# A change to a kernel

A Trainium2 kernel in Tile. Each change is traced through the code before it is run; then its result is given, and at the end why.

## The inputs

From the reference program:

~~~python
kernel_name = 'mk_adj_ffn_d4_adj_256_4dbff5'
~~~

The reference program's inputs, by name, type and shape:

~~~text
x: float32 [2708, 256]
adj: int32 [2708, 2708]
L0_gnn_Wq: float32 [128, 256]
L0_gnn_Wk: float32 [128, 256]
L0_ffn_W_fx: float32 [512, 256]
L0_ffn_b_fx: float32 [512]
L0_ffn_W_x: float32 [512, 256]
L0_ffn_b_x: float32 [512]
L0_ffn_W_slice: float32 [64, 64]
L0_ffn_b_slice: float32 [64]
L0_ffn_temperature: float32 [1, 8, 1, 1]
L0_ffn_hy_in_w: float32 [1168, 512]
L0_ffn_hy_conv_w: float32 [640, 3]
L0_ffn_hy_conv_b: float32 [640]
L0_ffn_hy_dt_bias: float32 [8]
L0_ffn_hy_A_log: float32 [8]
L0_ffn_hy_D: float32 [8]
L0_ffn_hy_fcD_w: float32 [8, 512]
L0_ffn_hy_norm_w: float32 [512]
L0_ffn_hy_out_w: float32 [512, 512]
L0_ffn_out_w: float32 [256, 512]
L0_ffn_out_b: float32 [256]
L1_gnn_W: float32 [256, 256]
L1_gnn_a1: float32 [64]
L1_gnn_a2: float32 [64]
L1_ffn_W1: float32 [256, 1024]
L1_ffn_b1: float32 [1024]
L1_ffn_Wg: float32 [1024, 8]
L1_ffn_bg: float32 [8]
L1_ffn_Wd: float32 [8, 1024, 256]
L1_ffn_bd: float32 [8, 256]
L2_gnn_W_w: float32 [256, 256]
L2_gnn_W_b: float32 [256]
L2_gnn_a: float32 [512, 1]
L2_ffn_ln1_w: float32 [256]
L2_ffn_ln2_w: float32 [256]
L2_ffn_wq: float32 [256, 256]
L2_ffn_wk: float32 [128, 256]
L2_ffn_wv: float32 [128, 256]
L2_ffn_wo: float32 [256, 256]
L2_ffn_router_w: float32 [8, 256]
L2_ffn_w1: float32 [8, 682, 256]
L2_ffn_w2: float32 [8, 256, 682]
L2_ffn_w3: float32 [8, 682, 256]
L3_gnn_W: float32 [256, 256]
L3_gnn_a: float32 [512, 1]
L3_ffn_weight: float32 [256, 256]
L3_ffn_bias: float32 [256]
~~~

## The kernel

This version passes the check below. Parts that the changes do not touch are left out, as marked.

~~~python
from contextlib import ExitStack, contextmanager, nullcontext
import concourse.bass as bass
import concourse.tile as tile
from concourse import mybir
from concourse._compat import with_exitstack
from concourse.masks import make_identity, make_lower_triangular, make_upper_triangular
F32 = mybir.dt.float32
I32 = mybir.dt.int32
U8 = mybir.dt.uint8
AF = mybir.ActivationFunctionType
ALU = mybir.AluOpType
AX = mybir.AxisListType
PSUM = bass.MemoryType.PSUM
P = 128
N = 2708
D = 256
NT = (N + P - 1) // P
LAST = NT - 1
SPARE = 32
LN_EPS = 1e-5
SLOPE = 0.2
# ... lines 22 to 24 left out
def rows(t):
    return min(P, N - t * P)
# ... lines 27 to 30 left out
def tiles_of(start, length):
    return range(start // P, (start + length + P - 1) // P)
class Net:
    def __init__(self, tc, ctx, a):
        self.tc, self.nc, self.a = tc, tc.nc, a
        nc = tc.nc
        const = ctx.enter_context(tc.tile_pool(name="const", bufs=1))
        self.const = const
        self.ident = const.tile([P, P], F32, name="ident")
        make_identity(nc, self.ident)
        self.ones = const.tile([P, P], F32, name="ones")
        nc.vector.memset(self.ones, 1.0)
        self.ln_eps = self.value(LN_EPS, "ln_eps")
        self.minus_one = self.value(-1.0, "minus_one")
        self.X = const.tile([P, NT, D], F32, name="X")
# ... lines 46 to 53 left out
        self.stats = ctx.enter_context(tc.tile_pool(name="stats", bufs=2))
    def tail_sums(self, pool, work, et, V):
        nc = self.nc
        ps = pool.tile([P, D + 1], F32, name="acc")
# ... lines 58 to 62 left out
        ps = pool.tile([P, D + 1], F32, name="acc")
# ... lines 64 to 69 left out
    def load_rows(self, pool, ap, n, name, parts=P, engine=None):
# ... lines 71 to 73 left out
    def load_weight(self, pool, ap, name, engine=None):
# ... lines 75 to 78 left out
    def ln_stats(self):
        ln = Stats(self)
        for t0 in range(0, NT, 4):
            ln.sums(t0, min(t0 + 4, NT))
            ln.roots(t0, min(t0 + 4, NT))
        self.var = ln.mv[:, :, 1]
        return ln.mean, ln.rstd
    def normed(self, out, t, ln):
        mean, rstd = ln
        r = rows(t)
        return self.nc.vector.tensor_scalar(
            out[:r], self.X[:r, t, :], mean[:r, t : t + 1], rstd[:r, t : t + 1], ALU.subtract, ALU.mult
        )
    def transposed(self, psum, src, r, tag="tp"):
        ps = psum.tile([P, 2, P], F32, name="tp", tag=tag)
        for c in range(2):
            self.nc.tensor.transpose(ps[:, c, :r], src[:r, c * P : (c + 1) * P], self.ident[:r, :r])
        return ps
    def matmul_k(self, out, lhsT, rhs, first=True, last=True):
        n = lhsT.shape[1]
        for c in range(n):
            self.nc.tensor.matmul(out, lhsT[:, c, :], rhs[:, c, :], start=first and c == 0, stop=last and c == n - 1)
class Stats:
    def __init__(self, net):
        self.net = net
        self.mv = net.stats.tile([P, NT, 2], F32, name="mv")
        self.sd = net.stats.tile([P, NT], F32, name="sd")
        self.rstd = net.stats.tile([P, NT], F32, name="rstd")
        self.mean = self.mv[:, :, 0]
    def sums(self, t0, t1, root=True):
        net, nc = self.net, self.net.nc
        g = slice(t0, t1)
        if t1 == NT:
            nc.vector.memset(self.mv[:, g, :], 1.0)
        for t in range(t0, t1):
            r = rows(t)
            st = net.stats.tile([P, 6], F32, name="bnst")
            nc.vector.bn_stats(st[:r], net.X[:r, t, :])
            last = nc.vector.bn_aggr(self.mv[:r, t, :], st[:r])
        if root:
            self.root = nc.scalar.activation(self.sd[:, g], self.mv[:, g, 1], AF.Sqrt, bias=net.ln_eps)
        return last
    def roots(self, t0, t1):
        return self.net.nc.vector.reciprocal(self.rstd[:, t0:t1], self.sd[:, t0:t1])
    def newton(self, pool, t0, t1):
        return inverse_root(self.net, pool, self.mv[:, t0:t1, 1], 1.0, LN_EPS, "nr", self.rstd[:, t0:t1])
def cosine_gnn(net, ctx, kept, x_in):
    nc, tc, a, X = net.nc, net.tc, net.a, net.X
    net.mask = ctx.enter_context(tc.tile_pool(name="mask", bufs=1)).tile([P, NT, N], U8, name="mask")
    nc.gpsimd.memset(net.mask[:, LAST, :], 0)
    with ExitStack() as ctx:
        big = ctx.enter_context(tc.tile_pool(name="g0big", bufs=1))
        rawp = ctx.enter_context(tc.tile_pool(name="g0raw", bufs=4))
        rowp = ctx.enter_context(tc.tile_pool(name="g0row", bufs=3))
# ... lines 133 to 140 left out
        for t0, t1, engine in ((0, 8, nc.sync), (8, 16, nc.scalar), (16, NT - 1, nc.sync)):
# ... lines 142 to 151 left out
        def columns(i0, iw):
            for g in groups:
                t0, n, r = g[0], len(g), rows(g[0])
# ... lines 155 to 162 left out
        def load_rows_of(i):
            row = rowp.tile([P, N], I32, name="row")
# ... lines 165 to 171 left out
        ln = net.ln_stats()
        with tc.tile_pool(name="g0p", bufs=2, space=PSUM) as psum, tc.tile_pool(name="g0w", bufs=3) as work:
            pairs = [range(t, t + 2) for t in range(0, NT - 2, 2)] + [range(NT - 2, NT - 1), range(NT - 1, NT)]
            held = {}
            def project(g):
                n, r = len(g), rows(g[0])
                ps = psum.tile([P, 2, 2, P], F32, name="tp")
                for k, t in enumerate(g):
                    net.normed(F[:, t, :D], t, ln)
                    for c in range(2):
                        nc.tensor.transpose(ps[:, k, c, :r], F[:r, t, c * P : (c + 1) * P], net.ident[:r, :r])
                ft = work.tile([P, 2, 2, P], F32, name="ft")
                nc.scalar.copy(ft[:, :n, :, :r], ps[:, :n, :, :r])
                pq = psum.tile([P, 2, 2, P], F32, name="pq")
                for k in range(n):
                    net.matmul_k(pq[:r, k].rearrange("p a b -> p (a b)"), ft[:, k, :, :r], w)
                held[g] = pq
            def normalise(g):
                n, r, t0 = len(g), rows(g[0]), g[0]
# ... lines 191 to 215 left out
        work = ctx.enter_context(tc.tile_pool(name="g0work", bufs=3))
# ... lines 217 to 265 left out
def inverse_root(net, pool, v, scale, eps, name, out=None):
# ... lines 267 to 275 left out
    for _ in range(3):
# ... lines 277 to 280 left out
def slice_logits(net, pool):
    nc, tc, a = net.nc, net.tc, net.a
    H, G, HC = 8, 64, 512
    wf = pool.tile([P, 2, HC], F32, name="wf")
    bf = pool.tile([P, HC], F32, name="bf")
    with tc.tile_pool(name="s_f", bufs=1) as fp, tc.tile_pool(name="s_fp", bufs=1, space=PSUM) as psum:
# ... lines 287 to 317 left out
def slice_ffn(net, wf, bf, early):
    nc, tc, a, X = net.nc, net.tc, net.a, net.X
    H, G, HC, L, CONV, NS = 8, 64, 512, 64, 640, 64
    with ExitStack() as ctx:
        big = ctx.enter_context(tc.tile_pool(name="s_big", bufs=1))
# ... lines 323 to 326 left out
        with ExitStack() as c2:
# ... lines 328 to 334 left out
            ln = net.ln_stats()
            with tc.tile_pool(name="s_t", bufs=3) as work, tc.tile_pool(
                name="s_tp", bufs=1, space=PSUM
            ) as psum, tc.tile_pool(name="s_z", bufs=1, space=PSUM) as pz:
                zacc = [pz.tile([P, D + 1], F32, name=f"z{m}") for m in range(4)]
                fs, pls, sws = {}, {}, {}
                def logits(t):
# ... lines 342 to 346 left out
                    ft = work.tile([P, 2, P], F32, name="ft")
                    nc.scalar.copy(ft[:, :, :r], ps[:, :, :r])
                    pl = pls[t] = psum.tile([P, HC], F32, name="pl", bufs=2)
                    net.matmul_k(pl[:r], ft[:, :, :r], wf)
                def softmax(t):
                    r = rows(t)
                    pl = pls.pop(t)
# ... lines 354 to 357 left out
                    nc.vector.tensor_reduce(m8[:r, 0, :], sw3, AX.X, ALU.max)
                    nc.vector.tensor_tensor(sw3, sw3, m8[:r, 0, :].unsqueeze(2).to_broadcast([r, H, G]), ALU.subtract)
                    nc.scalar.activation(sw[:r], sw[:r], AF.Exp)
                    nc.vector.tensor_reduce(m8[:r, 1, :], sw3, AX.X, ALU.add)
                    nc.vector.reciprocal(m8[:r, 1, :], m8[:r, 1, :])
                    nc.vector.tensor_tensor(sw3, sw3, m8[:r, 1, :].unsqueeze(2).to_broadcast([r, H, G]), ALU.mult)
                def products(t):
                    r = rows(t)
                    f, sw = fs.pop(t), sws.pop(t)
                    pt = psum.tile([P, 4, P], F32, name="pt")
                    for m in range(4):
                        nc.tensor.transpose(pt[:, m, :r], sw[:r, m * P : (m + 1) * P], net.ident[:r, :r])
                    for m in range(4):
                        nc.tensor.matmul(zacc[m], sw[:r, m * P : (m + 1) * P], f[:r], start=t == 0, stop=t == NT - 1)
                    nc.scalar.copy(swt[:, :, span(t)], pt[:, :, :r])
# ... lines 373 to 387 left out
        with tc.tile_pool(name="s_op", bufs=3, space=PSUM) as psum:
# ... lines 389 to 393 left out
def hydra(net, wp, zs, wfx, bfx, hyin, hyout, outw, mix):
    nc, tc, a = net.nc, net.tc, net.a
    H, L, HC = 8, 64, 512
    ident = net.ident
    with tc.tile_pool(name="h_w", bufs=1) as w, tc.tile_pool(name="h_p", bufs=3, space=PSUM) as psum:
        def transposes(src, n, name):
            ps = psum.tile([P, n, L], F32, name="hp", tag="hp")
            for m in range(n):
                nc.tensor.transpose(ps[:, m, :], src[:, m * P : (m + 1) * P], ident[:L, :L])
            t = w.tile([P, n, L], F32, name=name)
            nc.scalar.copy(t, ps)
# ... lines 405 to 407 left out
        for c in range(2):
            ps = psum.tile([P, HC], F32, name="hp", tag="hp")
            for m in range(4):
                nc.tensor.transpose(ps[:, m * P : (m + 1) * P], zs[:, m, c * P : (c + 1) * P], ident)
            nc.scalar.copy(zt[:, c, :], ps)
        ps = psum.tile([1, HC], F32, name="hp", tag="hp")
        for m in range(4):
            nc.tensor.transpose(ps[:, m * P : (m + 1) * P], zs[:, m, D : D + 1], ident)
        nc.scalar.copy(ztr, ps)
        ps = psum.tile([L, HC], F32, name="hp", tag="hp")
        for h in range(H):
            hs = slice(h * L, (h + 1) * L)
# ... lines 420 to 422 left out
        nc.scalar.copy(u, ps)
# ... lines 424 to 432 left out
        nc.vector.tensor_tensor(dt, pdt, dtb.unsqueeze(1).to_broadcast([L, 2, H]), ALU.add)
        def conv(n, parts, offset, name):
            cw = w.tile([parts, n, 3], F32, name=f"cw{name}")
            nc.gpsimd.dma_start(
                cw, a["conv_w"][offset : offset + n * parts].rearrange("(n p) k -> p n k", p=parts)
            )
            cb = w.tile([parts, n], F32, name=f"cb{name}")
            nc.gpsimd.dma_start(cb, a["conv_b"][offset : offset + n * parts].rearrange("(n p) -> p n", p=parts))
            ps = psum.tile([parts, n, L], F32, name="hp", tag="hp")
            for m in range(n):
                o = HC + offset + m * parts
                net.matmul_k(ps[:, m, :], hyin[:, :, o : o + parts], ut)
            pad = w.tile([parts, n, L + 2], F32, name=f"pad{name}")
            nc.vector.memset(pad, 0.0)
            nc.scalar.copy(pad[:, :, 2:], ps)
            y = w.tile([parts, n, L], F32, name=f"y{name}")
            for m in range(n):
                nc.vector.tensor_scalar(
                    y[:, m, :], pad[:, m, 0:L], cw[:, m, 0:1], cb[:, m : m + 1], ALU.mult, ALU.add
                )
                for k in (1, 2):
                    nc.vector.scalar_tensor_tensor(
                        y[:, m, :], pad[:, m, k : k + L], cw[:, m, k : k + 1], y[:, m, :], ALU.mult, ALU.add
# ... lines 456 to 460 left out
        ps = psum.tile([L, HC], F32, name="hp", tag="hp")
        for m in range(4):
            nc.tensor.transpose(ps[:, m * P : (m + 1) * P], xt[:, m, :], ident)
        xr = w.tile([L, HC], F32, name="xr")
        nc.scalar.copy(xr, ps)
        e = w.tile([L, 2, H], F32, name="e")
        nc.vector.scalar_tensor_tensor(e, dt, -1.0, dt, ALU.mult, ALU.max)
        nc.scalar.activation(e, e, AF.Exp, scale=-1.0)
# ... lines 469 to 473 left out
        same = w.tile([L, 2, H], F32, name="same")
# ... lines 475 to 482 left out
        nc.scalar.activation(alog, alog, AF.Exp)
        la = w.tile([L, 2, H], F32, name="la")
        nc.vector.scalar_tensor_tensor(
            la, dt, -1.0, alog.unsqueeze(1).to_broadcast([L, 2, H]), ALU.mult, ALU.mult
# ... lines 487 to 502 left out
        for way in range(2):
            ps = psum.tile([L, H, L], F32, name="hp", tag="hp")
            for h in range(H):
                col = la[:, way, h : h + 1].to_broadcast([L, L])
# ... lines 507 to 514 left out
            nc.scalar.activation(k, k, AF.Exp)
            gm = w.tile([L, L], F32, name=f"gm{way}")
            nc.vector.tensor_tensor(gm, g, lower if way else upper, ALU.mult)
            nc.vector.tensor_tensor(k, k, gm.unsqueeze(1).to_broadcast([L, H, L]), ALU.mult)
            nc.vector.tensor_tensor(k, k, dt[:, way, :].unsqueeze(2).to_broadcast([L, H, L]), ALU.mult)
# ... lines 520 to 531 left out
        nc.vector.tensor_tensor(
            y.rearrange("p (h c) -> p h c", c=L),
            xr.rearrange("p (h c) -> p h c", c=L),
            fc.unsqueeze(2).to_broadcast([L, H, L]),
            ALU.mult,
        )
        py = psum.tile([L, HC], F32, name="hp", tag="hp")
        for h in range(H):
            hs = slice(h * L, (h + 1) * L)
# ... lines 541 to 546 left out
        nc.vector.tensor_reduce(ss, sq, AX.X, ALU.add)
        nc.scalar.activation(ss, ss, AF.Sqrt, bias=net.ln_eps[:L], scale=1.0 / HC)
# ... lines 549 to 556 left out
        nc.scalar.copy(ot, po)
        for h in range(H):
            b = slice(h % 2 * L, h % 2 * L + L)
            pm = psum.tile([P, D], F32, name="hp", tag="hp")
            nc.tensor.matmul(pm[b], ot[b, h // 2, :], outw[b, h // 2, :], start=True, stop=True)
            nc.scalar.copy(mix[b, h // 2, :], pm[b])
def fold_scores(net, pool, w, av, heads, width, name, out=None):
    nc = net.nc
    if out is None:
        out = pool.tile([P, 2, heads], F32, name=f"{name}o")
    tmp = pool.tile([P, heads, width], F32, name=f"{name}t")
    for c in range(2):
        nc.vector.tensor_tensor(
            tmp, w[:, c, : heads * width].rearrange("p (h d) -> p h d", d=width), av, ALU.mult
        )
        nc.vector.tensor_reduce(out[:, c, :], tmp, AX.X, ALU.add)
    return out
def gat_pairs(net, e, j, i0, iw, big_p, ratio):
    nc = net.nc
    v = e[:, :iw]
    i = slice(i0, i0 + iw)
    nc.scalar.activation(v, big_p[:, i], AF.Relu, bias=net.minus_one, scale=ratio)
    return nc.vector.scalar_tensor_tensor(v, v, 1.0, net.mask[:, j, i], ALU.add, ALU.mult)
def gat_heads(net, keep):
    nc, tc, a, X = net.nc, net.tc, net.a, net.X
    H, DH = 4, 64
    cols = chunks(512)
    Q = len(cols) // 2
    parts_of = (cols[:Q], cols[Q:])
    o = keep.tile([P, len(cols), 4 * P], F32, name="o")
    rds = [keep.tile([P, 4, 4, Q], F32, name=f"rd{p}") for p in range(2)]
    def add(p, n, psum, tag):
        i0, iw = cols[n]
        its = tiles_of(i0, iw)
        pt = psum.tile([P, 4, P], F32, name="aux", tag=tag)
        for c, i in enumerate(its):
            r = rows(i)
            nc.tensor.transpose(pt[:r, c, :], o[:, n, c * P : c * P + r], net.ident)
        y = o[:, n, :].rearrange("p (c k d) -> p c k d", c=4, k=2)
        for c0, c1, r in whole_and_rest(its):
            d = rds[p].rearrange("p c (k b) q -> p c k b q", b=2)[:r, c0:c1, :, n % 2, n // 2]
            nc.vector.tensor_tensor(
                y[:r, c0:c1],
                pt[:r, c0:c1, :].rearrange("p c (k d) -> p c k d", d=DH),
                d.unsqueeze(3).to_broadcast([r, c1 - c0, 2, DH]),
                ALU.mult,
            )
            xs = X[:r, its[0] + c0 : its[0] + c1, p * 2 * DH : (p + 1) * 2 * DH]
            last = nc.vector.tensor_tensor(xs, xs, y[:r, c0:c1].rearrange("p c k d -> p c (k d)"), ALU.add)
        return last
# ... lines 607 to 613 stand in the diff
        nc.gpsimd.memset(low, 0.0)
        nc.gpsimd.memset(low[SPARE : SPARE + 1, LAST, :, Q - 1], 1.0)
        nc.vector.memset(V[:, LAST], 0.0)
        nc.vector.memset(ratio[:, LAST], 0.0)
        nc.gpsimd.memset(zero, 0.0)
        with ExitStack() as c1:
            one = c1.enter_context(tc.tile_pool(name="g1one", bufs=1))
# ... lines 621 to 671 stand in the diff
                    ps[one_row, : H * DH], fsum[:, c : c + 1], w[:, c, : H * DH], start=c == 0, stop=c == 1
                )
# ... lines 674 to 680 stand in the diff
        wide = ctx.enter_context(tc.tile_pool(name="g1wide", bufs=2))
        small = ctx.enter_context(tc.tile_pool(name="g1small", bufs=2))
        pacc = ctx.enter_context(tc.tile_pool(name="g1acc", bufs=1, space=PSUM))
        pden = ctx.enter_context(tc.tile_pool(name="g1den", bufs=1, space=PSUM))
        paux = ctx.enter_context(tc.tile_pool(name="g1aux", bufs=1, space=PSUM))
        order = ctx.enter_context(ExitStack())
        order.enter_context(tc.manual_schedule(engines={mybir.EngineType.PE}))
        for p in range(2):
            heads = (2 * p, 2 * p + 1)
            acc = [pacc.tile([P, 512], F32, name=f"acc{n}", tag=f"acc{n}") for n in range(len(cols))]
            den = pden.tile([P, 512], F32, name="den")
            def values(e, j):
                for n, (i0, iw) in enumerate(cols):
                    for k, h in enumerate(heads):
                        half = slice(k * DH, (k + 1) * DH)
                        nc.tensor.matmul(
                            acc[n][half, :iw], V[:, j, h, :], e[n][:, k, :iw], start=j == 0, stop=j == NT - 1
                        )
            def weights(e, j):
                for q in range(Q):
                    for k, h in enumerate(heads):
                        for half in range(2):
                            n = 2 * q + half
                            iw = cols[n][1]
                            g = (2 * k + half) * 32
                            nc.tensor.matmul(
                                den[g : g + Q, :iw],
                                low[:, j, h, Q - 1 - q : 2 * Q - 1 - q],
                                e[n][:, k, :iw],
                                start=False,
                                stop=j == NT - 1 and q == Q - 1,
                                skip_group_check=True,
                            )
            nc.tensor.matmul(den, zero, big_p[0:1, 0, :512], start=True, stop=False, skip_group_check=True)
            for j in range(NT):
                e = []
                for c, part in enumerate(parts_of):
                    i0, iw = part[0][0], sum(w for _, w in part)
                    both = wide.tile([P, 2, iw], F32, name=f"e{c}")
                    for k, h in enumerate(heads):
                        gat_pairs(net, both[:, k, :], j, i0, iw, big_p[:, h, :], ratio[:, j, h : h + 1])
                    e += [both[:, :, m0 - i0 : m0 - i0 + mw] for m0, mw in part]
                for step in (values, weights) if j % 2 == 0 else (weights, values):
                    step(e, j)
                if p and j < len(cols):
                    add(0, j, paux, "aux")
            ds = small.tile([P, 512], F32, name="ds", bufs=1)
            nc.vector.tensor_copy(ds, den)
            pt = paux.tile([P, 4, P], F32, name="aux")
            for c in range(4):
                nc.tensor.transpose(pt[:, c, :], ds[:, c * P : (c + 1) * P], net.ident)
# ... lines 732 to 736 left out
            for n, (i0, iw) in enumerate(cols):
                (nc.vector.tensor_copy if n % 2 else nc.scalar.copy)(o[:, n, :iw], acc[n][:, :iw])
        order.close()
    return lambda n, psum, tag: add(1, n, psum, tag)
def first_max(nc, pool, p, rev, shape, r, name):
    mx = pool.tile([P, shape[0]], F32, name=f"{name}m")
    nc.vector.tensor_reduce(mx[:r], p, AX.X, ALU.max)
    oh = pool.tile([P, *shape], F32, name=f"{name}o")
    nc.vector.tensor_tensor(oh[:r], p, mx[:r].unsqueeze(2).to_broadcast([r, *shape]), ALU.is_equal)
    nc.vector.tensor_tensor(oh[:r], oh[:r], rev[:r].unsqueeze(1).to_broadcast([r, *shape]), ALU.mult)
    kx = pool.tile([P, shape[0]], F32, name=f"{name}k")
    nc.vector.tensor_reduce(kx[:r], oh[:r], AX.X, ALU.max)
    nc.vector.tensor_tensor(oh[:r], oh[:r], kx[:r].unsqueeze(2).to_broadcast([r, *shape]), ALU.is_equal)
    return oh, mx
def softmax8(nc, pool, p, n, r, name):
    m = pool.tile([P, n], F32, name=f"{name}x")
    b = m[:r].unsqueeze(2).to_broadcast([r, n, 8])
    nc.vector.tensor_reduce(m[:r], p, AX.X, ALU.max)
    nc.vector.tensor_tensor(p, p, b, ALU.subtract)
    nc.scalar.activation(p, p, AF.Exp)
    nc.vector.tensor_reduce(m[:r], p, AX.X, ALU.add)
    nc.vector.reciprocal(m[:r], m[:r])
    nc.vector.tensor_tensor(p, p, b, ALU.mult)
def top1_ffn(net, ctx):
    nc, tc, a, X = net.nc, net.tc, net.a, net.X
    E, HID = 8, 1024
    KC = HID // P
    with ExitStack() as inner:
        held = ExitStack()
        add = gat_heads(net, held.enter_context(tc.tile_pool(name="g1keep", bufs=1, side="right")))
        big = ctx.enter_context(tc.tile_pool(name="f1big", bufs=1))
# ... lines 768 to 772 left out
        for g in range(4):
            nc.vector.tensor_copy(add4[g * 32 : (g + 1) * 32], net.ident[g * 32 : (g + 1) * 32, g * 32 : g * 32 + E])
# ... lines 775 to 778 left out
        stats = Stats(net)
        ln = stats.mean, stats.rstd
# ... lines 781 to 785 left out
        ) as rp, tc.tile_pool(name="f1work", bufs=2) as work:
            w1 = work.tile([P, 2, HID], F32, name="w1", bufs=1)
            nc.gpsimd.dma_start(w1, a["f1_w1"].rearrange("(c p) m -> p c m", p=P))
            def features(its):
                ft = work.tile([P, 2, 512], F32, name="ft")
                for k, t in enumerate(its):
                    r = rows(t)
                    f = rp.tile([P, D], F32, name="f", bufs=2)
                    if last:
                        turn(net.normed, f, t, ln)
                    else:
                        net.normed(f, t, ln)
                    ps = net.transposed(ptp, f, r)
                    nc.vector.tensor_copy(ft[:, :, k * P : k * P + r], ps[:, :, :r])
                return ft
            last = None
            def turn(step, *args, **kw):
                nonlocal last
                with tc.issue_after(last.ins) if last else nullcontext():
                    last = step(*args, **kw)
            def hidden(ft, nw):
                wide, bufs = (512, 3) if nw == 512 else (nw, 2)
                halves = [work.tile([P, KC // 2, wide], F32, name=f"ht{wide}", bufs=bufs) for _ in range(2)]
                for k in range(KC):
                    ps = ph.tile([P, 512], F32, name="h")
                    for c in range(2):
                        nc.tensor.matmul(
                            ps[:, :nw], w1[:, c, k * P : (k + 1) * P], ft[:, c, :nw], start=c == 0, stop=c == 1
                        )
                    part = halves[k // (KC // 2)][:, k % (KC // 2), :]
                    nc.scalar.activation(part[:, :nw], ps[:, :nw], AF.Gelu, bias=b1[:, k : k + 1])
                return halves
            def store(its, halves, late=False, room=()):
                for k, t in enumerate(its):
                    r = rows(t)
                    for n, half in enumerate(halves):
                        hr = room.pop(0) if late else rp.tile([P, 512], F32, name="hr", bufs=3)
                        ps = pg.tile([P, 4, P], F32, name=f"hr{n}")
                        for c in range(KC // 2):
                            nc.tensor.transpose(ps[:r, c, :], half[:, c, k * P : k * P + r], net.ident)
                        (nc.scalar.copy if n or late else nc.vector.tensor_copy)(
# ... lines 827 to 830 left out
            def gate(its, halves, nw):
                ht = [half[:, k, :] for half in halves for k in range(KC // 2)]
                pq = pg.tile([P, 512], F32, name="pq")
                for c in range(KC):
                    g = c % 4 * 32
                    nc.tensor.matmul(pq[g : g + 32, :nw], wg[:, c, :], ht[c][:, :nw], start=c < 4, stop=c >= 4)
                q4 = rp.tile([P, 512], F32, name="q4", tag="hr", bufs=3)
                nc.vector.tensor_copy(q4[:, :nw], pq[:, :nw])
# ... lines 839 to 843 left out
                for _ in route.chunk(rp, pg, its[0], len(its), None):
                    pass
            blocks, kept = chunks(512), []
            tiles = [(tiles_of(*b)[0], tiles_of(*b)[-1] + 1) for b in blocks]
            turn(add, 0, ptp, "tp")
            turn(stats.sums, *tiles[0])
            turn(add, 1, ptp, "tp")
            turn(stats.roots, *tiles[0])
            ft = features(tiles_of(*blocks[0]))
            turn(stats.sums, *tiles[1], root=False)
            turn(add, 2, ptp, "tp")
            turn(stats.sums, *tiles[2], root=False)
            turn(stats.newton, rp, tiles[1][0], tiles[2][1])
            for n, (n0, nw) in enumerate(blocks):
                its = tiles_of(n0, nw)
                halves = hidden(ft, nw)
                if n + 1 < len(blocks):
                    ft = features(tiles_of(*blocks[n + 1]))
                if n == 0:
                    for m in range(3, len(blocks)):
                        turn(add, m, ptp, "tp")
                        turn(stats.sums, *tiles[m], root=False)
                    turn(stats.newton, rp, tiles[3][0], NT)
# ... lines 867 to 870 left out
                gate(its, halves, nw)
                kept.append((its, halves))
                if n + 2 < len(blocks):
                    stored = store(*kept.pop())
                    with tc.issue_after(stored.ins):
                        for e in range(2 * n, 2 * n + 2):
                            nc.sync.dma_start(wd[:, e], a["f1_wd"][e].rearrange("(c p) m -> p c m", p=P))
            spare = [work.tile([P, 2, 512], F32, name="spare", tag="ft") for _ in range(2)]
# ... lines 879 to 887 left out
        ) as py, tc.tile_pool(name="f1s", bufs=3) as sp, tc.tile_pool(name="f1wt", bufs=1) as one:
# ... lines 889 to 901 left out
            def numbers(group, at):
                g = slice(group[0], group[-1] + 1)
                here = slice(at, at + len(group))
                ps = pt.tile([P, len(group)], F32, name="node", bufs=1)
                nc.tensor.transpose(ps, rowed[here, :], net.ident[here, here])
                nc.vector.tensor_copy(number[:, g], ps)
                return ps
            def places(group, ps):
                g = slice(group[0], group[-1] + 1)
                at = sp.tile([P, E + 1], F32, name="at", bufs=1)[:, : len(group)]
# ... lines 912 to 921 left out
            def transposes(s):
                hr = held.pop(s)
                ht = sp.tile([P, 2, 4, P], F32, name="ht")
                for n in range(2):
                    ps = pt.tile([P, 4, P], F32, name=f"ht{n}", bufs=2)
                    for c in range(KC // 2):
                        nc.tensor.transpose(ps[:, c, :], hr[:, n, c, :], net.ident)
                    (nc.scalar.copy if n else nc.vector.tensor_copy)(ht[:, n], ps)
                return ht
            def expert(engine, s):
                if s < E:
                    return slice(s, s + 1)
# ... lines 934 to 986 left out
class Head:
    def __init__(self, net, pool, work, key, bias, engine=None):
        nc, a = net.nc, net.a
        self.net, self.work = net, work
        engine = engine or nc.gpsimd
        self.w = w = pool.tile([P, 2, D + 1], F32, name=f"{key}w")
        engine.dma_start(w[:, :, :D], a[f"{key}_w"].rearrange("(c p) m -> p c m", p=P))
        self.av = net.load_rows(work, a[f"{key}_a"], 2 * D, "av", engine=engine)
        self.a1 = pool.tile([P, 2, 1], F32, name=f"{key}a1")
# ... lines 996 to 1000 left out
    def fold(self):
        net, nc, work, av, bv = self.net, self.net.nc, self.work, self.av, self.bias
# ... lines 1003 to 1013 left out
def gat_single(net, key, head, feed, elu):
    nc, tc, a, X = net.nc, net.tc, net.a, net.X
    W = 6 * P
    w, a1, bias = head.w, head.a1, head.bias
    with ExitStack() as ctx:
        big = ctx.enter_context(tc.tile_pool(name=f"{key}big", bufs=1))
        small = ctx.enter_context(tc.tile_pool(name=f"{key}small", bufs=2))
        V = big.tile([P, NT, D + 1], F32, name="V")
        ratio = big.tile([P, NT], F32, name="ratio")
        big_p = big.tile([P, N], F32, name="big_p")
# ... lines 1024 to 1027 left out
        nc.scalar.activation(small.tile([P, 1], F32, name="warm", bufs=1), net.ln_eps, AF.Sqrt)
        blocks = chunks(512)
        parts = big.tile([P, NT // 2, 2], F32, name="parts")
        ln = Stats(net)
        with ExitStack() as c1:
            work = c1.enter_context(tc.tile_pool(name=f"{key}pre", bufs=2))
            psum = c1.enter_context(tc.tile_pool(name=f"{key}p", bufs=2, space=PSUM))
# ... lines 1035 to 1041 left out
            def project(n):
                n0, nw = blocks[n]
                its = tiles_of(n0, nw)
                ft = work.tile([P, 2, 512], F32, name="ft")
                for k in range(0, len(its), 2):
                    pair = its[k : k + 2]
                    ps = psum.tile([P, 2, 2 * P], F32, name="tp")
                    for m, t in enumerate(pair):
                        r, f = rows(t), fs.pop(t)
                        for c in range(2):
                            nc.tensor.transpose(
                                ps[:, c, m * P : m * P + r], f[:r, c * P : (c + 1) * P], net.ident[:r, :r]
                            )
                    pw = (len(pair) - 1) * P + rows(pair[-1])
                    for c in range(2):
                        nc.scalar.activation(
                            ft[:, c, k * P : k * P + pw],
                            ps[:, c, :pw],
                            AF.Copy,
                            accum_out=parts[:, 2 * n + k // 2, c : c + 1],
                        )
                    for m, t in enumerate(pair):
                        r = rows(t)
                        pv = psum.tile([P, D + 1], F32, name="pv", bufs=3)
                        net.matmul_k(pv[:r], ft[:, :, (k + m) * P : (k + m) * P + r], w)
                        low = V[:r, t, D : D + 1]
                        with tc.issue_after(ln.root.ins) if t == 0 else nullcontext():
                            nc.scalar.activation(low, pv[:r, D:], AF.Exp, scale=SLOPE)
                        nc.scalar.activation(ratio[:r, t : t + 1], pv[:r, D:], AF.Exp, scale=1.0 - SLOPE)
                        if n < 4:
                            nc.scalar.activation(V[:r, t, :D], pv[:r, :D], AF.Copy, scale=low)
                        else:
                            with tc.issue_after(last.ins):
                                nc.vector.tensor_scalar(V[:r, t, :D], pv[:r, :D], low, None, ALU.mult)
                ps = psum.tile([P, 512], F32, name="s1p")
                for c in range(2):
                    nc.tensor.matmul(
                        ps[:, :nw], a1[:, c, :].to_broadcast([P, P]), ft[:, c, :nw], start=c == 0, stop=c == 1
                    )
                nc.scalar.activation(
                    big_p[:, n0 : n0 + nw], ps[:, :nw], AF.Exp, scale=1.0 - SLOPE, bias=0.0 if bias is None else head.grow
                )
# ... lines 1084 to 1086 left out
            def turn(step, *args, **kw):
                nonlocal last
                with tc.issue_after(last.ins) if last else nullcontext():
                    new = step(*args, **kw)
                last = new or last
# ... lines 1092 to 1121 left out
            ps = psum.tile([P, D], F32, name="pv", bufs=3)
# ... lines 1123 to 1126 left out
        work = ctx.enter_context(tc.tile_pool(name=f"{key}work", bufs=3))
# ... lines 1128 to 1178 left out
def decoder_ffn(net, ctx):
    nc, tc, a = net.nc, net.tc, net.a
    big = ctx.enter_context(tc.tile_pool(name="d_big", bufs=1))
# ... lines 1182 to 1197 left out
        def head(work=None):
# ... lines 1199 to 1210 left out
        self.net, self.ctx = net, ctx
# ... lines 1212 to 1228 left out
class Routing:
    E = 8
    def __init__(self, net, pool, dram, choices, key):
        nc, tc, E = net.nc, net.tc, self.E
        self.net, self.pool, self.key, self.choices = net, pool, key, choices
        self.tiles = slot_tiles(choices)
# ... lines 1235 to 1240 left out
        self.one = pool.tile([P, choices, NT, E], F32, name=f"{key}one")
# ... lines 1242 to 1248 left out
        self.before = pool.tile([P, P], F32, name=f"{key}before")
        make_upper_triangular(nc, self.before, diag=False)
# ... lines 1251 to 1258 left out
        S = self.tiles
        self.s = pool.tile([P, S], F32, name=f"{key}s")
        self.at = pool.tile([P, 1], F32, name=f"{key}at")
# ... lines 1262 to 1268 left out
        self.sums = pool.tile([P, 4, 4 + E], F32, name=f"{key}sums")
# ... lines 1270 to 1278 left out
        self.row = pool.tile([1, S], I32, name=f"{key}row")
# ... lines 1280 to 1288 left out
    def chunk(self, work, psum, t0, n, source, tag="pr"):
        net, nc, tc, E = self.net, self.net.nc, self.net.tc, self.E
        key = self.key
        rest = self.logits[:, t0 : t0 + n, :]
        for c in range(self.choices):
            one, _ = first_max(nc, work, rest, net.rev, (n, E), P, f"{key}f{c}")
# ... lines 1295 to 1312 left out
        ps = psum.tile([P, n, E], F32, name="rank", tag=tag)
# ... lines 1314 to 1327 left out
        for k in range(n):
            r = rows(t0 + k)
            if self.choices == 1:
                row = self.tag[:, t0 + k, 0:1]
            else:
                row = source(t0 + k)
# ... lines 1334 to 1345 left out
        ps = psum.tile([P, E], F32, name="so_many", tag=tag)
        nc.tensor.matmul(ps, self.net.ones, self.count, start=True, stop=True)
# ... lines 1348 to 1354 left out
    def finish(self, psum=None, tag="total"):
        net, nc, tc, E, S = self.net, self.net.nc, self.net.tc, self.E, self.tiles
        past, total, whole, sums = self.past, self.total, self.whole, self.sums
        n = sums[:, 0, 4:]
        with nullcontext(psum) if psum else tc.tile_pool(name=f"{self.key}finp", bufs=1, space=PSUM) as psum:
# ... lines 1360 to 1376 left out
        row = self.own = self.pool.tile([P, S], F32, name=f"{self.key}own")
# ... lines 1378 to 1389 left out
    def passed(self):
        E, S = self.E, self.tiles
# ... lines 1392 to 1398 left out
        nc, E, S = self.net.nc, self.E, self.tiles
# ... lines 1400 to 1419 left out
        more = self.net.nc.values_load(self.further, min_val=0, max_val=self.tiles * (1 + self.E * P))
# ... lines 1421 to 1431 left out
    def load(self, s, f, engine=None):
# ... lines 1433 to 1436 left out
        with nullcontext() if s in (self.E, self.usual) else self.net.tc.issue_after(self.loaded.ins):
            row = sync.value_load(
# ... lines 1439 to 1444 left out
    def where(self, work, s, f, cut=False):
# ... lines 1446 to 1448 left out
        at = work.tile([P, 1], F32, name="second", bufs=3)
# ... lines 1450 to 1463 left out
        tc.declare_no_dep(i.ins, group=f"{self.key}results", reason="rows are distinct")
# ... lines 1465 to 1468 left out
        net, nc, X = self.net, self.net.nc, self.net.X
        loaded = []
        queues = nc.sync, nc.gpsimd
        for n, (n0, nw) in enumerate(chunks(512)):
# ... lines 1473 to 1495 left out
def attention(net, route, ln2, router, weights, mixture):
    nc, tc, a, X = net.nc, net.tc, net.a, net.X
    G, DH = 2, 64
    cols = chunks(512)
    halves = (slice(0, DH), slice(DH, P))
    with ExitStack() as ctx:
        one = ctx.enter_context(tc.tile_pool(name="a_one", bufs=1))
        core = ctx.enter_context(ExitStack())
        rp = core.enter_context(tc.tile_pool(name="a_r", bufs=2))
# ... lines 1505 to 1508 left out
        ln = net.ln_stats()
        both = one.tile([P, NT], F32, name="both")
        square = one.tile([P, NT], F32, name="square")
        for t0, t1 in ((0, 4), (4, 12), (12, NT)):
# ... lines 1513 to 1517 left out
        big = core.enter_context(tc.tile_pool(name="a_big", bufs=1))
        qp = core.enter_context(tc.tile_pool(name="a_q", bufs=2))
        sp = core.enter_context(tc.tile_pool(name="a_s", bufs=4))
        s1 = core.enter_context(tc.tile_pool(name="a_s1", bufs=2))
# ... lines 1522 to 1527 left out
        pp = proj.enter_context(tc.tile_pool(name="a_p", bufs=2))
# ... lines 1529 to 1536 left out
        def project(n):
# ... lines 1538 to 1541 left out
            ft = pp.tile([P, 2, 512], F32, name="ft")
# ... lines 1543 to 1547 left out
            for k in range(0, len(its), 2):
                pair = its[k : k + 2]
                ps = aux.tile([P, 2, 2 * P], F32, name="tp", tag="aux")
# ... lines 1551 to 1556 left out
                nw = (len(pair) - 1) * P + rows(pair[-1])
                nc.scalar.copy(ft[:, :, k * P : k * P + nw], ps[:, :, :nw])
                yield
            ps = aux.tile([P, 4, G, DH], F32, name="pv", tag="aux")
# ... lines 1561 to 1588 left out
        outs, sums, es = {}, {}, {}
# ... lines 1590 to 1643 left out
        def send(n, rp, aux, tag="aux"):
# ... lines 1645 to 1667 left out
            root = inverse_root(net, rp, ss, 1.0 / D, 1e-6, "rr")
            yield
            for k in range(0, len(its), 2):
                pair = its[k : k + 2]
                ps = aux.tile([P, 2, 2 * P], F32, name="tp", tag=tag)
# ... lines 1673 to 1678 left out
                nw = (len(pair) - 1) * P + rows(pair[-1])
# ... lines 1680 to 1712 left out
        ready, closed, ending, at = [0], [], [], [0, 0, 0]
        with tc.manual_schedule(engines={mybir.EngineType.PE}):
            for _ in project(0):
                pass
            steps = [
# ... lines 1718 to 1757 left out
def experts(net, route, weights, after, rest, head, shares):
# ... lines 1759 to 1761 left out
    with ExitStack() as ctx:
        work = ctx.enter_context(tc.tile_pool(name="e_work", bufs=2))
        pf = ctx.enter_context(tc.tile_pool(name="e_f", bufs=1, space=PSUM))
        ph = ctx.enter_context(tc.tile_pool(name="e_h", bufs=1, space=PSUM))
        py = ctx.enter_context(tc.tile_pool(name="e_y", bufs=1, space=PSUM))
        w2 = weights.w2
        fs, fts, tos, es, halves, hhs = {}, {}, {}, {}, {}, {}
        def fetch(s, engine=None):
            fs[s] = work.tile([P, D + 2], F32, name="f", bufs=E)
            route.load(s, fs[s], engine)
        def front(s):
            f = fs[s]
            ps = net.transposed(pf, f, P)
            ft = fts[s] = work.tile([P, 2, P], F32, name="ft", bufs=3)
# ... lines 1776 to 1824 left out
        def through(s0, s1, beside=iter(()), cut=False):
# ... lines 1826 to 1881 left out
        def routing():
            pool = ctx.enter_context(ExitStack())
            yield from rest(pool.enter_context(tc.tile_pool(name="e_r", bufs=1)), pf, "tp")
# ... lines 1885 to 1898 left out
            nc.scalar.activation(work.tile([P, 1], F32, name="warm", bufs=1), net.ln_eps, AF.Silu)
# ... lines 1900 to 1907 left out
        return route.combine(ctx.enter_context(net.tc.tile_pool(name="g2y", bufs=1)))
    gat_single(net, "g2", head, results, False)
def elu_gnn(net, kept, head, route):
    def results(ctx):
        rest = route.combine(ctx.enter_context(net.tc.tile_pool(name="g3y", bufs=1)))
# ... lines 1913 to 1918 left out
def linear_ffn(net, out):
    nc, tc, a, X = net.nc, net.tc, net.a, net.X
    with ExitStack() as ctx:
        big = ctx.enter_context(tc.tile_pool(name="f3big", bufs=1))
        work = ctx.enter_context(tc.tile_pool(name="f3work", bufs=3))
        psum = ctx.enter_context(tc.tile_pool(name="f3p", bufs=3, space=PSUM))
        w = net.load_weight(big, a["f3_wT"], "w")
        b = net.load_rows(big, a["f3_b"], D, "b")
        ln = net.ln_stats()
        for t in range(NT):
# ... lines 1929 to 1932 left out
            ft = work.tile([P, 2, P], F32, name="ft")
# ... lines 1934 to 1941 left out
def net_kernel(ctx, tc, a, out):
    nc = tc.nc
    net = Net(tc, ctx, a)
    dram = ctx.enter_context(tc.tile_pool(name="dram", bufs=1, space=bass.MemoryType.DRAM))
    kept = dram.tile([N, N], U8, name="kept")
    net.hs = dram.tile([Routing.E * CAP, D + 2], F32, name="hs")
# ... lines 1948 to 1956 left out
    with ExitStack() as mixture:
        head, route = decoder_ffn(net, mixture)
        with ExitStack() as graph:
            net.mask = graph.enter_context(tc.tile_pool(name="mask2", bufs=1)).tile([P, NT, N], U8, name="mask2")
# ... lines 1961 to 1971 left out
def mark_empty(net):
    row = net.mask[SPARE : SPARE + 1, LAST, :]
# ... lines 1974 to 1981 left out
def layout(inp):
# ... lines 1983 to 1989 left out
    pair = [0, 2, 1, 3]
# ... lines 1991 to 2062 left out
~~~

## The check

Each version is built for the chip and then run in the instruction-level simulator with its race detector on. The run must end, and the outputs must be finite and agree with the reference within bounds. A version can fail by a data race, a semaphore race, a deadlock, NaN or inf, wrong values, a read of memory that it has not written, or a refusal by the build. The simulator fills memory that was never written with NaN and refuses most reads of bytes that still belong to an earlier tile. Tile gives a tile its slot at its first write; tiles of one tag take their slots in the order in which the code first writes them, while other ready work may be reordered; a deadlock over slots is found when the kernel is built. The race detector takes semaphore waits and drains, with what follows from them, as order. Queue order serves between TensorE's matmuls and transposes, except in the row-tile case below; on another engine it does not order a compute instruction's write after an earlier compute instruction's read, whatever the distance. It also counts as data races, when nothing orders them, two engines on one PSUM bank and 32-partition quadrant, reads included; two matmuls from different row tiles of one tiling mode into one bank and quadrant; and two Pool instructions in which different Q7 cores both read or both write the same 16 partitions, the cores being counted from each operand's start partition. A wait on an engine's compute instruction covers its earlier compute instructions. Most reads of SBUF or PSUM bytes last written under another tensor's name are refused, padding included.

## Change 1, to the kernel above

~~~diff
--- before.py
+++ after.py
@@ -607,7 +607,7 @@
     with ExitStack() as ctx:
         big = ctx.enter_context(tc.tile_pool(name="g1big", bufs=1))
         big_p = big.tile([P, H, N], F32, name="big_p")
-        ratio = big.tile([P, NT, H], F32, name="ratio")
+        ratio = big.tile([P, NT, 2 * H], F32, name="ratio")
         V = big.tile([P, NT, H, DH], F32, name="V")
         low = big.tile([P, NT, H, 2 * Q - 1], F32, name="low")
         zero = big.tile([1, P], F32, name="zero1")
@@ -621,51 +621,109 @@
             work = c1.enter_context(tc.tile_pool(name="g1work", bufs=3))
             psum = c1.enter_context(tc.tile_pool(name="g1p", bufs=1, space=PSUM))
             fsum = one.tile([P, 2], F32, name="fsum")
-            spread = one.tile([P, 2, P], F32, name="spread")
-            w = one.tile([P, 2, H * DH + H], F32, name="w")
-            nc.gpsimd.dma_start(w[:, :, : H * DH], a["g1_w"].rearrange("(c p) m -> p c m", p=P))
+            HD = H * DH
+            w = one.tile([P, 2, HD + 2 * H], F32, name="w")
+            nc.gpsimd.dma_start(w[:, :, :HD], a["g1_w"].rearrange("(c p) m -> p c m", p=P))
             av = one.tile([P, 2, DH], F32, name="av")
             for n in range(2):
                 nc.gpsimd.dma_start(av[:, n, :], a[f"g1_a{n + 1}"].partition_broadcast(P))
-            a1 = fold_scores(net, one, w, av[:, 0, :].unsqueeze(1).to_broadcast([P, H, DH]), H, DH, "a1")
-            a2 = fold_scores(net, one, w, av[:, 1, :].unsqueeze(1).to_broadcast([P, H, DH]), H, DH, "a2")
-            nc.vector.tensor_copy(w[:, :, H * DH :], a2)
-            nc.vector.memset(spread, 0.0)
-            nc.vector.tensor_copy(spread.rearrange("p c (h k) -> p c h k", h=H)[:, :, :, 0], a1)
-            ln = net.ln_stats()
+            for n in range(2):
+                fold_scores(
+                    net, one, w, av[:, n, :].unsqueeze(1).to_broadcast([P, H, DH]), H, DH, f"a{n + 1}",
+                    w[:, :, HD + (1 - n) * H : HD + (2 - n) * H],
+                )
+            spread = [one.tile([P, H, 32], F32, name=f"spread{k}") for k in range(4)]
+            for t in spread:
+                nc.gpsimd.memset(t, 0.0)
+            ln = Stats(net)
+            for t0 in range(0, NT - 2, 4):
+                ln.sums(t0, t0 + 4)
+                ln.roots(t0, t0 + 4)
+            with tc.issue_after(ln.root.ins):
+                nc.scalar.activation(one.tile([P, 1], F32, name="warm"), net.ln_eps, AF.Exp)
+            ln.sums(NT - 2, NT, root=False)
+            ln.newton(one, NT - 2, NT)
             parts = one.tile([P, len(cols), 2], F32, name="parts")
-            for n, (n0, nw) in enumerate(cols):
-                ft = work.tile([P, 2, 512], F32, name="ft")
-                for k, t in enumerate(tiles_of(n0, nw)):
+            steps = [(n, k) for n, (n0, nw) in enumerate(cols) for k in range(0, len(tiles_of(n0, nw)), 2)]
+            fts, lines = {}, {}
+            def pair_of(n, k):
+                return list(enumerate(tiles_of(*cols[n])))[k : k + 2]
+            def turn(n, k):
+                if k == 0:
+                    fts[n] = work.tile([P, 2, 512], F32, name="ft", bufs=2)
+                pair = pair_of(n, k)
+                ps = psum.tile([P, 2, 2 * P], F32, name="tp", bufs=2)
+                for m, t in pair:
+                    r, o = rows(t), (m - k) * P
+                    f = work.tile([P, D], F32, name="f", bufs=4)
+                    net.normed(f, t, (ln.mean, ln.rstd))
+                    for c in range(2):
+                        nc.tensor.transpose(ps[:, c, o : o + r], f[:r, c * P : (c + 1) * P], net.ident[:r, :r])
+                pw = (len(pair) - 1) * P + rows(pair[-1][1])
+                nc.scalar.copy(fts[n][:, :, k * P : k * P + pw], ps[:, :, :pw])
+            def project(n, k):
+                n0, nw = cols[n]
+                for m, t in pair_of(n, k):
                     r = rows(t)
-                    f = work.tile([P, D], F32, name="f")
-                    net.normed(f, t, ln)
-                    ps = net.transposed(psum, f, r)
-                    nc.scalar.copy(ft[:, :, k * P : k * P + r], ps[:, :, :r])
-                    pv = psum.tile([P, H * DH + H], F32, name="pv", bufs=2)
-                    net.matmul_k(pv[:r], ft[:, :, k * P : k * P + r], w)
-                    s2 = pv[:r, H * DH :]
+                    pv = psum.tile([P, HD + 2 * H], F32, name="pv", bufs=3)
+                    net.matmul_k(pv[:r], fts[n][:, :, m * P : m * P + r], w)
                     lt = low[:r, t, :, Q - 1]
-                    nc.scalar.activation(lt, s2, AF.Exp, scale=SLOPE)
-                    nc.scalar.activation(ratio[:r, t, :], s2, AF.Exp, scale=1.0 - SLOPE)
+                    nc.scalar.activation(ratio[:r, t, :], pv[:r, HD:], AF.Exp, scale=1.0 - SLOPE)
+                    nc.scalar.activation(lt, pv[:r, HD : HD + H], AF.Exp, scale=SLOPE)
+                    nc.gpsimd.tensor_copy(spread[t % 4][:r, :, 0], ratio[:r, t, H:])
                     nc.vector.tensor_tensor(
                         V[:r, t],
-                        pv[:r, : H * DH].rearrange("p (h d) -> p h d", d=DH),
+                        pv[:r, :HD].rearrange("p (h d) -> p h d", d=DH),
                         lt.unsqueeze(2).to_broadcast([r, H, DH]),
                         ALU.mult,
                     )
-                nc.vector.tensor_reduce(parts[:, n, :], ft[:, :, :nw], AX.X, ALU.add)
-                ps = psum.tile([P, 512], F32, name="s1p")
-                net.matmul_k(ps[:, :nw], spread, ft[:, :, :nw])
-                s1 = work.tile([P, 512], F32, name="s1")
-                nc.scalar.copy(s1[:, :nw], ps[:, :nw])
-                ps = psum.tile([P, H, 512], F32, name="pp")
-                for h in range(H):
-                    row = slice(32 * h, 32 * h + 1)
-                    nc.tensor.matmul(ps[:, h, :nw], net.ones[row, :], s1[row, :nw], start=True, stop=True)
-                nc.scalar.activation(big_p[:, :, n0 : n0 + nw], ps[:, :, :nw], AF.Exp, scale=1.0 - SLOPE)
+                if m * P + P >= nw:
+                    nc.vector.tensor_reduce(parts[:, n, :], fts[n][:, :, :nw], AX.X, ALU.add)
+            def line(n, k):
+                if k == 0:
+                    lines[n] = psum.tile([P, 512], F32, name="line")
+                for m, t in pair_of(n, k):
+                    r = rows(t)
+                    nc.tensor.transpose(
+                        lines[n][:, m * P : m * P + r],
+                        spread[t % 4][:r].rearrange("p h k -> p (h k)"),
+                        net.ident[:r, :r],
+                    )
+            def broadcast(n):
+                n0, nw = cols[n]
+                s1 = work.tile([P, 512], F32, name="s1", bufs=2)
+                nc.vector.tensor_copy(s1[:, :nw], lines.pop(n)[:, :nw])
+                for c0 in range(0, nw, 2 * P):
+                    cw = min(2 * P, nw - c0)
+                    yield
+                    ps = psum.tile([P, H, 2 * P], F32, name="pp")
+                    for h in range(H):
+                        row = slice(32 * h, 32 * h + 1)
+                        nc.tensor.matmul(
+                            ps[:, h, :cw], net.ones[row, :], s1[row, c0 : c0 + cw], start=True, stop=True
+                        )
+                    nc.scalar.copy(big_p[:, :, n0 + c0 : n0 + c0 + cw], ps[:, :, :cw])
+            with tc.manual_schedule(engines={mybir.EngineType.PE}):
+                turn(*steps[0])
+                later = iter(())
+                for s in range(len(steps) + 1):
+                    if s < len(steps):
+                        project(*steps[s])
+                    if s + 1 < len(steps):
+                        turn(*steps[s + 1])
+                    next(later, None)
+                    if s:
+                        line(*steps[s - 1])
+                        n, k = steps[s - 1]
+                        if s == len(steps) or steps[s][0] > n:
+                            for _ in later:
+                                pass
+                            later = broadcast(n)
+                            next(later)
+                for _ in later:
+                    pass
             nc.vector.tensor_reduce(fsum, parts.rearrange("p n c -> p c n"), AX.X, ALU.add)
-            ps = psum.tile([P, H * DH + H], F32, name="pv", bufs=2)
+            ps = psum.tile([P, HD + 2 * H], F32, name="pv", bufs=3)
             one_row = slice(SPARE, SPARE + 1)
             for c in range(2):
                 nc.tensor.matmul(
@@ -674,7 +732,7 @@
             nc.vector.tensor_scalar(
                 V[one_row, LAST].rearrange("p h d -> p (h d)"), ps[one_row, : H * DH], 1.0 / N, None, ALU.mult
             )
-            ps = psum.tile([NT, P], F32, name="s1p")
+            ps = psum.tile([P, 512], F32, name="line")[:NT, :P]
             nc.tensor.transpose(ps, net.empty, net.ident)
             nc.vector.tensor_copy(net.flags, ps)
             mark_empty(net)
~~~

### Trace

1. Hunks in order.
- Hunk 1: `ratio` widens from H=4 to 2H=8 columns per tile.
- Hunk 2a: `w` grows to 264 columns; `fold_scores` writes a2 into columns 256:260 and a1 into 260:264.
- Hunk 2b: four SBUF `spread{k}` tiles [P,4,32], zeroed on GpSimd.
- Hunk 2c: `Stats` in groups of 4 up to tile 20, a warm Exp, Newton for tiles 20:22.
- Hunk 2d: `turn`, `project`, `line`, `broadcast`. PSUM tags are `tp` (bufs 2), `pv` (bufs 3), `line`, and `pp` [P,4,256]. TensorE runs under `manual_schedule`.
- Hunk 2e: the last `pv` is resized to 264 columns, bufs 3.
- Hunk 3: the flags transpose goes into `line[:NT, :P]`.

2. Sizes. NT = 22, with 20 rows in the last tile (2708 − 2688). `cols` is taken as five blocks of 512 and one of 148; the body of `chunks` is left out. `steps` has 5×2+1 = 11 entries, and the last is (5,0) with tiles 20 and 21.

3. PSUM count, per partition.
- `tp`: 2×256×4 = 2048 B, one bank, two bufs, 2 banks.
- `pv`: 264×4 = 1056 B, padded to a bank, 3 banks.
- `line`: 2048 B, 1 bank.
- `pp`: 4×256×4 = 4096 B, 2 banks.
- The total is 8 of 8 banks, 16384 B. The old version used 1+2+1+4 = 8 banks, so the whole PSUM is free at this point and the new set fits.

4. `ratio` columns. `activation(ratio[:r, t, :], pv[:r, HD:], Exp, scale=0.8)` writes exp(0.8·s2) into 0:4 and exp(0.8·s1) into 4:8. For n=0 (a1), `HD + (1 - n) * H : HD + (2 - n) * H` gives 260:264; for n=1 it gives 256:260. The later read `ratio[:, j, h : h + 1]` has h<4 and gets the s2 term as before. `lt` reads `pv[:r, HD : HD + H]`, also s2. `nc.vector.memset(ratio[:, LAST], 0.0)` covers all 8 columns of rows 20..127 of tile 21. `fold_scores` reads only `w[:, c, : heads * width]`, which the DMA fills.

5. Statistics. `range(0, 20, 4)` covers tiles 0..19 with Sqrt and reciprocal. `sums(20, 22, root=False)` has `t1 == NT`, so it memsets `mv[:, 20:22]` to 1.0, and `newton` writes `rstd[:, 20:22]` from finite values. The body of `inverse_root` is left out. `ln_stats` also set `net.var`; its readers are left out, so that is not decided here. The warm Exp reads `net.ln_eps`, a constant written at start.

6. `turn` and `project` indices. In step (0,2) the pair is m=2,3, so o = 0, 128 and pw = 256, copied to `ft[:, :, 256:512]`. In step (5,0) o = 0, 128 with r = 128, 20, so pw = 148, and columns 0:148 of both halves are written before the copy. The local `o` shadows the outer tile only inside `turn`. The test `m * P + P >= nw` gives 256 < 512 for m=1, is true for m=3, and gives 256 ≥ 148 for block 5. Each `parts[:, n]` is therefore written once, after the whole block is in `ft`.

7. `spread` reuse. Is a slot overwritten before `line` reads it? Code order at s=1 is project(tiles 2,3 → spread 2,3), turn, line(tiles 0,1). At s=2 it is project(tiles 4,5 → spread 0,1), which follows line(tiles 0,1) from s=1. At s=10 project writes tiles 20,21 into spread 0,1, then line(step 9) reads tiles 18,19 from spread 2,3, and at s=11 line reads tiles 20,21. Every read comes before the next write, and Tile adds the waits for these accesses to one tile. Source and destination of the GpSimd copy both start at partition 0, so each Q7 core stays on its own 16 partitions. Both operands are in SBUF, which GpSimd may touch. The transpose puts head h on row 32h of `line`, with zeros elsewhere from the memset.

8. Slots under the fixed TensorE order. `line` has one slot. Block 0 is written at s=1 and s=2; at s=2, `steps[2][0] = 1 > 0` starts `broadcast(0)`, and its `next(later)` traces the VectorE copy into `s1` before the first yield. `lines[1]` is first written at s=3, after that copy, whose inputs are earlier TensorE work. At s=3 and s=4, `next(later, None)` issues the two chunks of block 0. `ft` has 2 slots: block 2 is first written at s=3, and block 0 was last read at s=1. Each `pv`, `tp` and `pp` tile is read by an instruction traced right after its matmuls. No cycle over slots appears.

9. `pp` bank layout. The tile is [P,4,256] fp32, so each head takes 1024 B per partition.
- h=0: bytes 0..1023, bank 0.
- h=1: bytes 1024..2047, bank 0.
- h=2 and h=3: bank 1.
The passing version had [P,4,512], 2048 B per head, one bank each.

10. Which row tile does each matmul use? `row = slice(32 * h, 32 * h + 1)` selects one partition of `net.ones` and of `s1`. The Trainium skill, TensorE: Matmul & The Clock Gate, states that the row position comes from the start partition of the operands. So h=0..3 run in row tiles 0, 32, 64 and 96, with the same shape K=1, M=128, hence one tiling mode. Each output `ps[:, h, :cw]` spans all 128 partitions, all four quadrants.

11. Does anything separate h=0 from h=1? They are traced back to back in `for h in range(H)`, with no instruction between them. Both read the same `s1` tile, so the wait for the VectorE copy falls before h=0 and not between the two. The wait for the `pp` slot also falls at the first write. Tile gives two TensorE instructions on one bank queue order only, and that does not serve across row tiles. `manual_schedule` fixes the issue order and adds no completion wait. The Trainium skill, PSUM — Partial Sum Buffer, states that different row tiles must not access one bank together and that such writes raise a collision error. The check counts this exact pair as a data race. It first occurs at s=3, block 0, c0=0, on h=0 and h=1 in bank 0, then on h=2 and h=3 in bank 1, and it repeats in all 11 chunks.

12. Values in `pp`, apart from the race. Each matmul has `start=True`, which clears bits over the bank but leaves the data, and nothing accumulates. The copy gives `big_p` = exp(0.8·s1), as the old Exp did. For block 5, cw = 148 and only written columns are read.

13. Tail. The last `pv` matches its tag in shape and bufs. `line[:NT, :P]` is [22,128] at partition 0, in a slot freed by the copy in `broadcast(5)`, which is traced earlier.

14. Weighing. The build should succeed: 8 banks fit, operands are legal and no slot cycle was found. Indices and values hold on the printed lines. The fault of step 11 is present on every schedule, because halving the `pp` width puts two row tiles into one bank with no wait between them. The forecast is a data race on PSUM at the first broadcast chunk.

Verdict before the run: it fails with a data race (chance of passing: 6 in 100).

### Result

The version failed with a data race.

~~~text
PsumBankConflict: PSUM bank conflict (core 0): PE WRITE(pp_3859) and the earlier PE WRITE(pp_3859) both use PSUM bank 6, partitions 0-31, and nothing orders them: the earlier instruction is PE instruction #1316 and engine PE is only synchronized with PE instructions through #1307. PSUM collision: two Tensor Engine matmuls from different row tiles (stationary operands at SBUF partitions 0 and 32, tiling mode 32x128) write the same PSUM bank quadrant (partitions 0-127 and 0-127) without ordering. The PE array runs different row tiles of one tiling mode concurrently; on trn2 this is NRT error 1004 (PSUM_COLLISION) at 4 or more fp32 columns per matmul and silently wrong sums at 1-2 columns.
Prior Instruction I-3860 :  PE Matmult wait:S[DVE_49]>=903 out=[dt.float32@pp_3859_set:[[1024, 128], [1, 256]]] in=[dt.float32@s1_3831_set:[[512, 1], [1, 256]], dt.float32@ones_63_set:[[128, 1], [1, 128]]] start_tensor_calc=True stop_tensor_calc=True tile_size=(32, 128) tile_position=(0, 0) 
Current Instruction I-3861 :  PE Matmult out=[dt.float32@pp_3859_set+256:[[1024, 128], [1, 256]]] in=[dt.float32@s1_3831_set+16384:[[512, 1], [1, 256]], dt.float32@ones_63_set+4096:[[128, 1], [1, 128]]] start_tensor_calc=True stop_tensor_calc=True tile_size=(32, 128) tile_position=(32, 0) 
~~~

## Trying a fix

Step 11 found it: `pp_3859`, bank 6, takes PE writes I-3860 and I-3861 (heads 0 and 1, row positions 0 and 32) unordered. A repair must give concurrent heads separate banks within two; one-bank per-head tiles, two slots, keep the other pools intact.

~~~diff
--- before.py
+++ after.py
@@ -694,14 +694,11 @@
                 s1 = work.tile([P, 512], F32, name="s1", bufs=2)
                 nc.vector.tensor_copy(s1[:, :nw], lines.pop(n)[:, :nw])
-                for c0 in range(0, nw, 2 * P):
-                    cw = min(2 * P, nw - c0)
-                    yield
-                    ps = psum.tile([P, H, 2 * P], F32, name="pp")
-                    for h in range(H):
-                        row = slice(32 * h, 32 * h + 1)
-                        nc.tensor.matmul(
-                            ps[:, h, :cw], net.ones[row, :], s1[row, c0 : c0 + cw], start=True, stop=True
-                        )
-                    nc.scalar.copy(big_p[:, :, n0 + c0 : n0 + c0 + cw], ps[:, :, :cw])
+                for h in range(H):
+                    if h % 2 == 0:
+                        yield
+                    row = slice(32 * h, 32 * h + 1)
+                    ps = psum.tile([P, 512], F32, name="pp", bufs=2)
+                    nc.tensor.matmul(ps[:, :nw], net.ones[row, :], s1[row, :nw], start=True, stop=True)
+                    nc.scalar.copy(big_p[:, h, n0 : n0 + nw], ps[:, :nw])
             with tc.manual_schedule(engines={mybir.EngineType.PE}):
                 turn(*steps[0])
~~~

Heads 0 and 1 now write different banks. Head 2 reuses head 0's slot only after the ScalarE copy, which itself waits for head 0's matmul; head 3 follows head 1 likewise. PSUM stays at 2+3+1+2 = 8 banks. Two yields per block keep the pipeline, and the final loop drains block 5. Slot waits depend only on earlier TensorE work, so no cycle is expected. A fault later in the kernel, or a left-out reader of `net.var`, remains the risk. Chance of passing: 86 in 100.

The patched version passed the check.

The pass confirms the build, slot order and values in the simulator; it was not run on a chip. The patch cures the fault. "A repair must give concurrent heads separate banks" is too strong: a completion wait between them would also serve. It gives up the 256-column chunks and the copy shared by heads: a full block now takes four ScalarE copies instead of two, and block 5 four instead of one.

## Why change 1 failed

The rule that decides the case comes from the Trainium skill, PSUM — Partial Sum Buffer: matmuls from different row tiles must not write one bank together, and software has to order them. A chip would be harmed: the page reports error 1004 at 4 or more fp32 columns, and the two matmuls that the message names write 256.

Before the change the same loop was protected by `[P, H, 512]`, one bank per head.

The trace in hindsight. Steps 9 to 11 decided it, and they hold.

Step 9's "bank 0" counts within the tile, while the message counts over the whole of PSUM. The pair is likely the first chunk of block 0, as step 11 forecast; the message does not name the block.

Steps 2 and 8 rested on the left-out `chunks`, step 5 on `inverse_root` and the readers of `net.var`. The patched version differs from the failing one only in `broadcast`, and its pass settles those doubts and the eight-bank count for this check. Step 8's slot order was for the old `pp` tile; the pass covers the two-slot form that replaced it. The trace named no second fault, and none showed.

To carry over. When a change narrows a PSUM tile whose slices are written by matmuls with operands at different start partitions (0, 32, 64, 96), recount the bytes per slice against the 2 KiB bank. Two row tiles of one tiling mode in one bank and quadrant need a wait or an explicit drain between them, or a bank each.
